# A change to a kernel

A Trainium2 kernel in Tile for eight cores. Each change is traced through the code before it is run; then its result is given, and at the end why.

## The inputs

From the reference program:

~~~python
kernel_name = 'mk_seq_preln_d1_jaxref_r8_508f17'
~~~

The reference program's inputs, by name, type and shape, before any split over the cores:

~~~text
L0_attn_x: bfloat16 [8, 256, 128]
L0_attn_w_attn: bfloat16 [128, 384]
L0_attn_b_attn: bfloat16 [384]
L0_attn_w_proj: bfloat16 [128, 128]
L0_attn_b_proj: bfloat16 [128]
L0_ffn_Wqkv: bfloat16 [6, 128, 3072]
L0_ffn_q_scale: bfloat16 [6, 64]
L0_ffn_k_scale: bfloat16 [6, 64]
L0_ffn_Wo: bfloat16 [6, 1024, 128]
L0_ffn_ln_g: bfloat16 [6, 128]
L0_ffn_ln_b: bfloat16 [6, 128]
L0_ffn_W1: bfloat16 [6, 128, 682]
L0_ffn_b1: bfloat16 [6, 682]
L0_ffn_W2: bfloat16 [6, 341, 128]
L0_ffn_b2: bfloat16 [6, 128]
~~~

## The kernel

This version passes the check below. Parts that the changes do not touch are left out, as marked.

~~~python
import math
import ml_dtypes
import numpy as np
import concourse.bass as bass
from concourse import mybir
F32 = mybir.dt.float32
BF16 = mybir.dt.bfloat16
ALU = mybir.AluOpType
ACTF = mybir.ActivationFunctionType
AX = mybir.AxisListType
L = 6
H = 16
NEG = -1.0e30
LN_SET = "natural_log_exp_and_others"
GELU_SET = "gelu_and_others"
def input_shard_spec():
    return {"L0_attn_x": (("core_a", "core_b", "hbm"), None, None)}
def _consts():
    P = 128
    cols = {}
    parts = []
    pos = 0
    def add(name, arr):
        nonlocal pos
        arr = np.asarray(arr, np.float32).reshape(P, -1)
        cols[name] = (pos, arr.shape[1])
        parts.append(arr)
        pos += arr.shape[1]
# ... lines 29 to 34 left out
    sel = np.zeros((P, L, P))
# ... lines 36 to 72 left out
    add("rot", np.stack([np.tile(x, (4, 1)) for x in tabs], 1))
    return np.concatenate(parts, 1).astype(ml_dtypes.bfloat16), cols
class Buf:
    def __init__(self, make, ptag=None):
        self.make, self.ptag, self._t = make, ptag, None
    @property
    def t(self):
        if self._t is None:
            self._t = self.make()
        return self._t
    def __getitem__(self, k):
        return self.t[k]
class Op:
    __slots__ = ("alts", "eng", "cost", "fn", "deps", "succ", "allocs", "frees", "table", "prio", "bias", "left", "ready", "idx", "end")
class Graph:
    CAP = {"qk": 2, "e": 1, "sc": 4, "m": 1}
    BIAS = 4500
    SLACK = 0
    LAT = {"PE": 210, "ACT": 160, "DVE": 150, "POOL": 170, "DMA": 0}
    def __init__(self):
        self.ops, self.wr, self.rd, self.users = [], {}, {}, {}
        self.bias = 0
    def op(self, alts, r=(), w=(), table=None, ready=0):
        o = Op()
        o.alts, o.table, o.ready = alts, table, ready
        o.eng, o.cost, o.fn = min(alts, key=lambda a: a[1])
        o.bias = self.bias
        o.idx, o.succ, o.allocs, o.frees = len(self.ops), [], [], []
        deps = {}
        for k in r:
            for p in self.wr.get(k, ()):
                deps[p.idx] = p
        for k in w:
            for p in self.wr.get(k, ()):
                deps[p.idx] = p
            for p in self.rd.get(k, ()):
                deps[p.idx] = p
        for k in r:
            self.rd.setdefault(k, []).append(o)
        for k in w:
            if self.rd.get(k):
                self.rd[k] = []
                self.wr[k] = []
            self.wr.setdefault(k, []).append(o)
        deps.pop(o.idx, None)
        o.deps = list(deps.values())
        for b in {k[0] if isinstance(k, tuple) else k for k in list(r) + list(w)}:
            if isinstance(b, Buf) and b.ptag:
                if b not in self.users:
                    o.allocs.append(b)
                self.users[b] = self.users.get(b, [])
                self.users[b].append(o)
        self.ops.append(o)
        return o
# ... lines 127 to 141 left out
        held = {}
# ... lines 143 to 205 left out
def kernel(tc, ins, outs):
# ... lines 207 to 211 left out
    with ExitStack() as st:
        cp = st.enter_context(tc.tile_pool(name="const", bufs=1))
        wk = st.enter_context(tc.tile_pool(name="work", bufs=2))
        pools = {t: st.enter_context(tc.psum_pool(name="ps" + t, bufs=n)) for t, n in Graph.CAP.items()}
        ncol = carr.shape[1]
        ct = cp.tile([128, ncol], BF16, name="ct")
        x_in = cp.tile([128, 2, 128], BF16, name="x_in")
        nc.sync.dma_start(out=x_in[:], in_=ins["L0_attn_x"][0].rearrange("(u p) c -> p u c", p=128))
        wat = cp.tile([128, 384], BF16, name="wat")
# ... lines 221 to 223 left out
        brow = cp.tile([1, 384], BF16, name="brow")
        nc.scalar.dma_start(out=brow[:], in_=ins["L0_attn_b_attn"][:].unsqueeze(0))
        vec = cp.tile([128, 128], BF16, name="vec")
# ... lines 227 to 231 left out
        scl = cp.tile([24, 32], BF16, name="scl")
        nc.scalar.dma_start(out=scl[0:12, :], in_=ins["L0_ffn_q_scale"][:, :].rearrange("l (a f) -> (l a) f", a=2))
        nc.sync.dma_start(out=scl[12:24, :], in_=ins["L0_ffn_k_scale"][:, :].rearrange("l (a f) -> (l a) f", a=2))
        wpr = cp.tile([128, 128], BF16, name="wpr")
        nc.scalar.dma_start(out=wpr[:], in_=ins["L0_attn_w_proj"][:, :])
        nc.sync.dma_start(out=ct[:, c0:ncol], in_=cdram[:, c0:ncol])
        b1m = cp.tile([128, 682], BF16, name="b1m")
        nc.gpsimd.memset(b1m[:], 0.0)
        nc.sync.dma_start(out=b1m[0:6, :], in_=ins["L0_ffn_b1"][:, :])
        wraw = [cp.tile([128, 2048], BF16, name="wraw", tag="wraw", bufs=2) for l in range(L)]
        wv = [cp.tile([128, 1024], BF16, name=f"wv{l}") for l in range(L)]
        wo = [cp.tile([128, 8, 128], BF16, name=f"wo{l}") for l in range(L)]
        w1 = [cp.tile([128, 682], BF16, name=f"w1_{l}") for l in range(L)]
        w2 = [cp.tile([128, 3, 128], BF16, name=f"w2_{l}") for l in range(L)]
        wqk = [cp.tile([128, 2, 4, 2, 128], BF16, name=f"wqk{l}") for l in range(L)]
        for l in range(L):
            nc.gpsimd.memset(w2[l][:, 2, :], 0.0)
        for l in range(L):
            nc.sync.dma_start(out=wraw[l][:], in_=ins["L0_ffn_Wqkv"][l, :, 0:2048])
            nc.sync.dma_start(out=wv[l][:], in_=ins["L0_ffn_Wqkv"][l, :, 2048:3072])
            nc.sync.dma_start(out=wo[l][:], in_=ins["L0_ffn_Wo"][l].rearrange("(c p) o -> p c o", p=128))
            nc.sync.dma_start(out=w1[l][:], in_=ins["L0_ffn_W1"][l])
            nc.sync.dma_start(out=w2[l][0:114, 0:2, :], in_=ins["L0_ffn_W2"][l, 0:228, :].rearrange("(k p) o -> p k o", p=114))
            nc.sync.dma_start(out=w2[l][1:114, 2, :], in_=ins["L0_ffn_W2"][l, 228:341, :])
        def C(name):
            a, n = ccols[name]
            return ct[:, a:a + n]
        ident = C("ident")
        sel = C("sel").rearrange("p (l t) -> p l t", l=L)
        eps = cp.tile([128, 1], F32, name="eps")
        nc.vector.memset(eps[:], 1e-5)
        tiny = cp.tile([128, 1], F32, name="tiny")
        nc.vector.memset(tiny[:], 2.0 ** -60)
        vbuf = [[[cp.tile([128, 8, 65], BF16, name=f"v_{hf}{b}{s}") for s in range(2)] for b in range(2)] for hf in range(2)]
        for hf in range(2):
            for b in range(2):
                for s in range(2):
                    nc.gpsimd.memset(vbuf[hf][b][s][:, :, 64:65], 1.0)
        Rall = cp.tile([128, 2 + 2 * L, H], F32, name="Rall")
        x1T = cp.tile([128, 2, 128], F32, name="x1T")
        mine = cp.tile([128, 2, 128], BF16, name="mine")
        cvec = cp.tile([128, 19], F32, name="cvec")
        gcol = lambda l: cvec[:, l:l + 1]
        bcol = lambda l: cvec[:, 6 + l:7 + l]
        b2col = lambda l: cvec[:, 12 + l:13 + l]
        bpcol = cvec[:, 18:19]
        scol = cp.tile([128, 24], F32, name="scol")
        nscol = cp.tile([128, 24], F32, name="nscol")
        OFF = (0, 114, 227)
        def mm(o, lhsT, rhs, start, stop=True):
            return nc.tensor.matmul(o, lhsT, rhs, start=start, stop=stop, skip_group_check=True)
        def rows(r):
            return slice(32 * r, 32 * r + 32)
        def network(SAFE):
            G = Graph()
            def P_(tag, dt=F32):
                return Buf(lambda: pools[tag].tile([128, 512 if dt == F32 else 1024], dt, name=tag, tag=tag), tag)
            def S_(name, shape, dt=BF16, bufs=2, tag=None):
                return Buf(lambda: wk.tile(shape, dt, name=name, tag=tag or name, bufs=bufs))
            def a_(n, fn, psum=True, ptr=0):
                return ("ACT", (51 if psum else 93) + 0.833 * n + 93 * ptr, fn)
            def d_(n, fn, mode=1, extra=0):
                return ("DVE", 68 + 1.042 * n / mode + extra, fn)
            def p_(n, fn, per=1.89):
                return ("POOL", 139 + per * n, fn)
            def act(n, fn, r, w, psum=True, ptr=0, table=None):
                G.op([a_(n, fn, psum, ptr)], r, w, table)
            def dve(n, fn, r, w, mode=1, extra=0, ready=0):
                G.op([d_(n, fn, mode, extra)], r, w, ready=ready)
            def pool(cost, fn, r, w, ready=0):
                G.op([("POOL", cost, fn)], r, w, ready=ready)
            def pe(cols, n, fn, r, w, ready=0):
                G.op([("PE", 0.5 * cols + 3 * n + 60, fn)], r, w, ready=ready)
            def tt(n, o, x, y, op, r, w):
                G.op([d_(n, lambda: nc.vector.tensor_tensor(o(), x(), y(), op), 2), p_(n, lambda: nc.gpsimd.tensor_tensor(o(), x(), y(), op))], r, w)
            def cpy(n, o, x, r, w, mode=1):
                G.op([d_(n, lambda: nc.vector.tensor_copy(o(), x()), mode), a_(n * (2 if mode == 2 else 1), lambda: nc.scalar.copy(o(), x()))], r, w)
            vp = P_("m", BF16)
            pe(128, 1, lambda: nc.tensor.transpose(vp[:, 0:128], vec[:], ident), [], [vp], ready=5000)
            dve(19, lambda: nc.vector.tensor_copy(cvec[:], vp[:, 0:19]), [vp], ["cvec"])
            sclx = S_("sclx", [24, 4, 32], bufs=1)
            dve(128, lambda: nc.vector.tensor_copy(sclx[:], scl[:, :].unsqueeze(1).to_broadcast([24, 4, 32])), [], [sclx], ready=5000)
            sp = P_("m")
            pe(24, 1, lambda: mm(sp[:, 0:24], sclx[:], ident[0:24, 0:24], True), [sclx], [sp])
            dve(24, lambda: nc.vector.tensor_scalar_mul(scol[:], sp[:, 0:24], 2.0 ** 20), [sp], ["scol"])
            dve(24, lambda: nc.vector.tensor_scalar_mul(nscol[:], sp[:, 0:24], -(2.0 ** 20)), [sp], ["nscol"])
            wq0 = S_("wq0", [128, H, 32], bufs=1)
            wk0 = S_("wk0", [128, H, 32], bufs=1)
            qx = S_("qx", [128, H, 32], bufs=1)
            kx = S_("kx", [128, H, 32], bufs=1)
            vx = S_("vx", [128, 128], bufs=1)
            pool(455, lambda: nc.gpsimd.memset(wq0[:], 0.0), [], [wq0])
            pool(455, lambda: nc.gpsimd.memset(wk0[:], 0.0), [], [wk0])
            pool(135, lambda: nc.gpsimd.memset(vx[:], 0.0), [], [vx])
            hd = lambda a, d=8: a.rearrange("p (h d) -> p h d", d=d)
            dve(128, lambda: nc.vector.tensor_copy(wq0[:, :, 0:8], hd(wat[:, 0:128])), [wq0], [wq0], 4, ready=3500)
# ... lines 328 to 348 left out
                    def f():
                        nc.tensor.transpose(tp[:, 0:128], xn[:], ident)
                        nc.tensor.transpose(tp[:, 128:256], x_in[:, u, :], ident)
# ... lines 352 to 359 left out
                    def proj0(w=w, x_=x_, dst=dst, gp=gp):
                        pt = P_("qk")
                        def f():
                            for j in range(2):
                                g = gp * 2 + j
                                o = pt[:, j * 256:(j + 1) * 256]
                                mm(o, w[:, 4 * g:4 * g + 4, :], xnT[:].rearrange("p u t -> p (u t)"), j == 0)
                                mm(o, x_[:, 4 * g:4 * g + 4, :], C("ext"), False)
                        pe(1024, 4, f, [(xnT, 0), (xnT, 1), w, x_], [pt])
                        dv = lambda: dst[:, 2 * gp:2 * gp + 2, :]
                        sv = lambda: pt[:].rearrange("p (j t) -> p j t", j=2)
                        cpy(512, dv, sv, [pt], [(dst, gp)])
# ... lines 372 to 375 left out
                def val0(u=u):
                    vt = v0[u]
                    pool(71, lambda: nc.gpsimd.memset(vt[:, :, 8:9], 1.0), [], [(vt, 1)])
                    pt = P_("e")
                    def f():
                        mm(pt[:, 0:128], xnT[:, u, :], wat[:, 256:384], True)
                        mm(pt[:, 0:128], sel[:, 0, :], vx[:], False)
                    pe(256, 2, f, [(xnT, u), vx], [pt])
                    dve(128, lambda: nc.vector.tensor_copy(vt[:, :, 0:8], hd(pt[:, 0:128])), [pt], [(vt, 0)])
                val0()
            p0 = {}
            def blk0(tb, sb, a, b, mask, neg):
                scs = [P_("sc") for r in range(4)]
                def f():
                    dg = sb == tb
                    if dg:
                        for r in range(4):
                            mm(scs[r][:].rearrange("p (g t) -> p g t", g=4), ident, C(mask).unsqueeze(1).to_broadcast([128, 4, 128]), True)
                    for g in range(4):
                        for r in range(4):
                            lo, ro = (sb, tb) if a is k0 else (tb, sb)
                            mm(scs[r][:, g * 128:(g + 1) * 128], a[rows(r), g, lo * 128:lo * 128 + 128], b[rows(r), g, ro * 128:ro * 128 + 128], (not dg) and g == 0)
                    if neg is not None:
                        for g in range(4):
                            for r in range(4):
                                mm(scs[r][:, g * 128:(g + 1) * 128], neg[:, r, g:g + 1].to_broadcast([128, 128]), ident, False)
                pe(2048 if sb == tb else 600, 20, f, qk0keys + ([neg] if neg else []), scs)
                return scs
            for tb in range(2):
                G.bias = 0 if tb else G.BIAS
                neg = None
                if SAFE:
                    neg = S_("nm0", [128, 4, 4])
                    mx = [S_("mx0", [128, 4, 4], F32, 4) for _ in range(tb + 1)]
                    for sb in range(tb + 1):
                        scs = blk0(tb, sb, q0, k0, "causalT", None)
                        for r in range(4):
                            dve(512, lambda r=r, m=mx[sb], sc=scs[r]: nc.vector.tensor_reduce(m[:, r, :], sc[:].rearrange("p (g t) -> p g t", g=4), axis=AX.X, op=ALU.max), [scs[r]], [(mx[sb], r)])
                    ks = [(m, r) for m in mx for r in range(4)]
                    if tb:
                        dve(16, lambda mx=mx: nc.vector.tensor_max(mx[0][:], mx[0][:], mx[1][:]), ks, ks[0:4])
                    dve(16, lambda mx=mx, neg=neg: nc.vector.tensor_scalar_mul(neg[:], mx[0][:], -1.0), ks, [neg])
                for sb in range(tb + 1):
                    scs = blk0(tb, sb, k0, q0, "causal", neg)
                    pp = S_(f"p0_{tb}{sb}", [128, 4, 4, 128], bufs=3, tag="P")
                    for r in range(4):
                        act(512, lambda r=r, pp=pp, sc=scs[r]: nc.scalar.activation(pp[:, r, :, :], sc[:].rearrange("p (g t) -> p g t", g=4), ACTF.Exp, scale=1.0 / math.sqrt(8.0)), [scs[r]], [(pp, r)], table="ln")
                    p0[tb, sb] = pp
            for tb in range(2):
                G.bias = 0 if tb else G.BIAS
                def av0(tb=tb):
                    av = P_("sc")
                    avv = lambda: av[:, 0:144].rearrange("p (h d) -> p h d", d=9)
                    rd = []
                    for sb in range(tb + 1):
                        rd += [(p0[tb, sb], r) for r in range(4)] + [(v0[sb], 0), (v0[sb], 1)]
                    def f():
                        first = True
                        for sb in range(tb + 1):
                            for h in range(H):
                                g, r = divmod(h, 4)
                                mm(avv()[:, h, :], p0[tb, sb][:, r, g, :], v0[sb][:, h, :], first)
                                first = False
                    pe(16 * 50 * (tb + 1), 16, f, rd, [av])
                    rc = Rall[:, tb, :]
                    dve(16, lambda: nc.vector.reciprocal(rc, avv()[:, :, 8]), [av], [("R", tb)], 1, 100)
                    at = S_("at0", [128, 128])
                    dve(128, lambda: nc.vector.tensor_tensor(hd(at[:]), avv()[:, :, 0:8], rc.unsqueeze(2).to_broadcast([128, H, 8]), ALU.mult), [av, ("R", tb)], [at])
                    tp = P_("e", BF16)
                    pe(128, 1, lambda: nc.tensor.transpose(tp[:, 0:128], at[:], ident), [at], [tp])
                    aT0 = S_("aT0", [128, 128])
                    dve(128, lambda: nc.vector.tensor_copy(aT0[:], tp[:, 0:128]), [tp], [aT0])
                    yp = P_("m")
                    pe(128, 1, lambda: mm(yp[:, 0:128], wpr[:], aT0[:], True), [aT0], [yp])
                    dve(128, lambda: nc.vector.scalar_tensor_tensor(x1T[:, tb, :], yp[:, 0:128], bpcol, x0T[:, tb, :], ALU.add, ALU.add), [yp, "cvec", (x0T, tb)], [("x1T", tb)], 1, 65)
                av0()
# ... lines 452 to 454 left out
            for l in range(L):
                t1 = cp.tile([128, 2, 2, 256], BF16, name=f"tab1_{l}", tag=f"tab1_{l}")
                t2 = cp.tile([128, 2, 2, 256], BF16, name=f"tab2_{l}", tag=f"tab2_{l}")
                tabs.append((t1, t2))
                for qk in (1, 0):
                    for ab in range(2):
                        j = qk * 12 + l * 2 + ab
                        for t_, c_, nm in ((t1, scol, "t1"), (t2, scol if ab == 0 else nscol, "t2")):
                            o_ = lambda t_=t_, qk=qk, ab=ab: t_[:, qk, ab, :]
                            i_ = lambda nm=nm, qk=qk: rot0[:, 2 * qk + (nm == "t2"), :]
                            G.op([d_(256, lambda o_=o_, i_=i_, c_=c_, j=j: nc.vector.tensor_scalar_mul(o_(), i_(), c_[:, j:j + 1]), 4, 65), ("ACT", 400, lambda o_=o_, i_=i_, c_=c_, j=j: nc.scalar.mul(o_(), i_(), c_[:, j:j + 1])), ("POOL", 600, lambda o_=o_, i_=i_, c_=c_, j=j: nc.gpsimd.tensor_scalar_mul(o_(), i_(), c_[:, j:j + 1]))], ["scol", "nscol"], [(nm, l, qk)], ready=7000)
                if not SAFE:
                    for qk in (1, 0):
                        for ab in range(2):
                            def perm(l=l, qk=qk, ab=ab):
                                src = wraw[l][:, qk * 1024:(qk + 1) * 1024].rearrange("p (g r a f) -> p a g r f", r=4, a=2, f=32)[:, ab]
                                nc.gpsimd.tensor_copy(wqk[l][:, qk, :, ab, :].rearrange("p g (r f) -> p g r f", f=32), src)
                            pool(550, perm, [], [("wqk", l, qk)], ready=9000 + 5000 * l)
            def center_norm(src):
                pt = P_("m")
                sq = S_("lnsq", [128, 128])
                lv = S_("lnlv", [128, 128], F32)
                rs = S_("lnrs", [128, 128], F32)
                pe(128, 1, lambda: mm(pt[:, 0:128], C("center"), src[:], True), [src], [(pt, 0)])
                act(128, lambda: nc.scalar.activation(sq[:], pt[:, 0:128], ACTF.Square), [(pt, 0)], [sq])
                pe(128, 1, lambda: mm(pt[:, 128:256], C("mean"), sq[:], True), [sq], [(pt, 1)])
                act(128, lambda: nc.scalar.activation(lv[:], pt[:, 128:256], ACTF.Ln, bias=eps[:]), [(pt, 1)], [lv], True, 1, "ln")
                act(128, lambda: nc.scalar.activation(rs[:], lv[:], ACTF.Exp, scale=-0.5), [lv], [rs], False, 0, "ln")
                return pt, rs
            def fix_xs(xs, hf, xprev):
                if hf == 0:
                    pool(60, lambda: nc.gpsimd.memset(xs[64:128, 0:1], 0.0), [], [xs])
                else:
                    pool(130, lambda: nc.gpsimd.tensor_copy(xs[64:128, 0:1], xprev[64:128, 127:128]), [xprev], [xs])
            xT, xs = [None, None], [None, None]
            for hf in range(2):
                G.bias = 0 if hf else G.BIAS
                def ln1(hf=hf):
                    b = S_("x1b", [128, 128])
                    pool(150, lambda: nc.gpsimd.tensor_copy(b[:], x1T[:, hf, :]), [("x1T", hf)], [b])
                    xc, rs = center_norm(b)
                    xt = S_("xT", [128, 128], F32, 8)
                    dve(128, lambda: nc.vector.tensor_tensor(xt[:], xc[:, 0:128], rs[:], ALU.mult), [(xc, 0), rs], [xt])
                    s_ = S_("xs", [128, 128], bufs=8)
                    pool(150, lambda: nc.gpsimd.tensor_copy(s_[0:64, :], xt[0:64, :]), [xt], [s_])
                    pool(150, lambda: nc.gpsimd.tensor_copy(s_[64:128, 1:128], xt[64:128, 0:127]), [xt], [s_])
                    fix_xs(s_, hf, xT[0])
                    xT[hf], xs[hf] = xt, s_
                ln1()
            def E(o, s):
                l, hf = o.l, o.hf
                qr = S_("qr", [128, 2, 512], bufs=3)
                sq = S_("sq", [128, 2, 512], bufs=3)
                rt = S_("rt", [128, 2, 2, 256], bufs=6)
                ru = S_("ru", [128, 2, 2, 256], bufs=2)
                p1 = S_("p1", [128, 2, 2, 256])
                p2 = S_("p2", [128, 2, 2, 256])
                rb = S_("rb", [128, 2, 256])
                lv = S_("lvq", [128, 512], F32)
                vt = vbuf[hf][l % 2][s]
                t1, t2 = tabs[l]
                tsl = slice(hf * 128, hf * 128 + 128)
                v4 = lambda a: a.rearrange("p a (g t) -> p a g t", g=2)
                for qk in (1, 0):
                    def half(qk=qk):
                        pt = P_("qk")
                        def f():
                            for ab in range(2):
                                for g in range(2):
                                    c = (ab * 2 + g) * 128
                                    mm(pt[:, c:c + 128], wqk[l][:, qk, 2 * s + g, ab, :], o.xs[:], ab == 0 and g == 0)
                        pe(512, 4, f, [o.xs, ("wqk", l, qk)], [pt])
                        cpy(512, lambda: qr[:, qk, :], lambda: pt[:], [pt], [(qr, qk)])
                        q_ = lambda: qr[:, qk, :]
                        sq_ = lambda: sq[:, qk, :]
                        G.op([a_(512, lambda: nc.scalar.activation(sq_(), q_(), ACTF.Square), False), d_(512, lambda: nc.vector.tensor_tensor(sq_(), q_(), q_(), ALU.mult), 2), p_(512, lambda: nc.gpsimd.tensor_tensor(sq_(), q_(), q_(), ALU.mult))], [(qr, qk)], [(sq, qk)])
                        qv = lambda: qr[:, qk].rearrange("p (a g t) -> p a g t", a=2, g=2)
                        tv = lambda t: t[:, qk, :, tsl].unsqueeze(2).to_broadcast([128, 2, 2, 128])
                        tt(512, lambda: v4(p1[:, qk]), qv, lambda: tv(t1), ALU.mult, [(qr, qk), ("t1", l, qk)], [(p1, qk)])
                        tt(512, lambda: v4(p2[:, qk]), qv, lambda: tv(t2), ALU.mult, [(qr, qk), ("t2", l, qk)], [(p2, qk)])
                        for ab in range(2):
                            tt(256, lambda ab=ab: ru[:, qk, ab, :], lambda ab=ab: p1[:, qk, ab, :], lambda ab=ab: p2[:, qk, 1 - ab, :], ALU.add, [(p1, qk), (p2, qk)], [(ru, qk, ab)])
                    half()
                vp = P_("qk")
                pe(512, 1, lambda: mm(vp[:], o.xs[:], wv[l][:, s * 512:(s + 1) * 512], True), [o.xs], [vp])
                cpy(512, lambda: vt[:, :, 0:64], lambda: vp[:].rearrange("p (h d) -> p h d", d=64), [vp], [("v", hf, l % 2, s)])
                n2 = P_("e")
                def f():
                    for qk in range(2):
                        for ab in range(2):
                            mm(n2[:, qk * 256:qk * 256 + 256], C("blk"), sq[:, qk, ab * 256:ab * 256 + 256], qk == 0 and ab == 0)
                pe(1024, 4, f, [(sq, 0), (sq, 1)], [n2])
                act(512, lambda: nc.scalar.activation(lv[:], n2[:], ACTF.Ln, scale=2.0 ** 40, bias=tiny[:]), [n2], [lv], True, 1, "ln")
                act(512, lambda: nc.scalar.activation(rb[:].rearrange("p a b -> p (a b)"), lv[:], ACTF.Exp, scale=-0.5), [lv], [rb], False, 0, "ln")
                dve(512, lambda: nc.vector.tensor_scalar_min(rb[:], rb[:], 1e12 * 2.0 ** -20), [rb], [rb], 4)
                for qk in range(2):
                    tt(512, lambda qk=qk: rt[:, qk], lambda qk=qk: ru[:, qk], lambda qk=qk: rb[:, qk].unsqueeze(1).to_broadcast([128, 2, 256]), ALU.mult, [rb, (ru, qk, 0), (ru, qk, 1)], [(rt, qk)])
                o.rot[s], o.v[s] = rt, (vt, ("v", hf, l % 2, s))
            def qv_(r, ab, g, t, qk, n=128, o=0):
                return t[rows(r), qk, ab, g * 128 + o:g * 128 + o + n]
            def scores(o, s, rp, qk, mask, nm):
                hf = o.hf
                W = 160 if hf else 128
                rt = o.rot[s]
                pr = o.prev.rot[s] if hf else None
                scs = [P_("sc") for r in range(2)]
                rd = [(rt, 0), (rt, 1)] + ([(pr, 1)] if hf else []) + ([nm] if nm else [])
                def f():
                    for i in range(2):
                        r = 2 * rp + i
                        mm(scs[i][:, 0:2 * W].rearrange("p (g t) -> p g t", g=2), ident, C(mask)[:, 0:W].unsqueeze(1).to_broadcast([128, 2, W]), True)
                        if nm is not None:
                            for g in range(2):
                                nb = nm[:, r, g:g + 1].to_broadcast([128, 128])
                                mm(scs[i][:, g * W:g * W + 128], nb, ident, False)
                                if hf:
                                    mm(scs[i][:, g * W + 128:g * W + 160], nb, ident[:, 0:32], False)
                    for ab in range(2):
                        for g in range(2):
                            for i in range(2):
                                r = 2 * rp + i
                                if qk:
                                    mm(scs[i][:, g * W:g * W + 128], qv_(r, ab, g, rt, 1), qv_(r, ab, g, rt, 0), False)
                                    if hf:
                                        mm(scs[i][:, g * W + 128:g * W + 160], qv_(r, ab, g, pr, 1), qv_(r, ab, g, rt, 0, 32), False)
                                else:
                                    mm(scs[i][:, g * W:g * W + 128], qv_(r, ab, g, rt, 0), qv_(r, ab, g, rt, 1), False)
                                    if hf:
                                        mm(scs[i][:, g * W + 128:g * W + 160], qv_(r, ab, g, rt, 0), qv_(r, ab, g, pr, 1, 32, 96), False)
                pe(4 * W + 4 * (W + 20), 10, f, rd, scs)
                return scs, W
            def M(o, s):
                nm = None
                if SAFE:
                    mx = S_("mx", [128, 4, 2], F32)
                    nm = S_("nm", [128, 4, 2])
                    for rp in range(2):
                        scs, W = scores(o, s, rp, 0, "maskT", None)
                        for i in range(2):
                            dve(2 * W, lambda r=2 * rp + i, sc=scs[i], W=W: nc.vector.tensor_reduce(mx[:, r, :], sc[:, 0:2 * W].rearrange("p (g t) -> p g t", g=2), axis=AX.X, op=ALU.max), [scs[i]], [(mx, 2 * rp + i)])
                    dve(8, lambda: nc.vector.tensor_scalar_mul(nm[:], mx[:], -1.0), [(mx, r) for r in range(4)], [nm])
                P = S_("P", [128, 4, 2, 160], bufs=3)
                for rp in range(2):
                    scs, W = scores(o, s, rp, 1, "mask", nm)
                    for i in range(2):
                        act(2 * W, lambda r=2 * rp + i, sc=scs[i], W=W: nc.scalar.activation(P[:, r, :, 0:W], sc[:, 0:2 * W].rearrange("p (g t) -> p g t", g=2), ACTF.Exp, scale=8.0), [scs[i]], [(P, 2 * rp + i)], table="ln")
                o.P[s] = P
            def T(o, s):
                l, hf = o.l, o.hf
                P, (vt, vk) = o.P[s], o.v[s]
                at = S_("at", [128, 512], bufs=3)
                for rp in range(2):
                    def half(rp=rp):
                        av = P_("sc")
                        avv = lambda: av[:, 0:260].rearrange("p (h d) -> p h d", d=65)
                        def f():
                            for g in range(2):
                                for i in range(2):
                                    r = 2 * rp + i
                                    mm(avv()[:, 2 * g + i, :], P[:, r, g, 0:128], vt[:, 4 * g + r, :], g + i == 0)
                            if hf:
                                for g in range(2):
                                    for i in range(2):
                                        r = 2 * rp + i
                                        mm(avv()[0:32, 2 * g + i, :], P[:, r, g, 128:160], o.prev.v[s][0][:, 4 * g + r, :], False)
                        pe((520 if hf else 260), 8, f, [(P, 2 * rp), (P, 2 * rp + 1), vk] + ([o.prev.v[s][1]] if hf else []), [av])
                        j = 2 + 2 * l + hf
                        rc = Rall[:, j, 8 * s + 4 * rp:8 * s + 4 * rp + 4]
                        dve(4, lambda: nc.vector.reciprocal(rc, avv()[:, :, 64]), [av], [("R", j, s, rp)], 1, 20)
                        ov = lambda: at[:].rearrange("p (g q i d) -> p q g i d", g=2, q=2, i=2)[:, rp]
                        v3 = lambda a: a.rearrange("p (g i) d -> p g i d", g=2)
                        dve(256, lambda: nc.vector.tensor_tensor(ov(), v3(avv()[:, :, 0:64]), v3(rc.unsqueeze(2).to_broadcast([128, 4, 64])), ALU.mult), [av, ("R", j, s, rp)], [(at, rp)])
                    half()
                tp = P_("sc", BF16)
                def f():
                    for i in range(4):
                        nc.tensor.transpose(tp[:, i * 128:(i + 1) * 128], at[:, i * 128:(i + 1) * 128], ident)
                pe(512, 4, f, [(at, 0), (at, 1)], [tp])
                cpy(512, lambda: o.aT[:, 4 * s:4 * s + 4, :], lambda: tp[:, 0:512].rearrange("p (i t) -> p i t", i=4), [tp], [(o.aT, s)], 2)
            def Wst(o):
                l, hf = o.l, o.hf
                y = P_("m")
                def f():
                    for c in range(8):
                        mm(y[:, 0:128], wo[l][:, c, :], o.aT[:, c, :], c == 0)
                pe(1024, 8, f, [(o.aT, 0), (o.aT, 1)], [y])
                x2 = S_("xT", [128, 128], F32, 8)
                s2 = S_("xs", [128, 128], bufs=8)
                dve(128, lambda: nc.vector.tensor_tensor(s2[64:128, 1:128], y[64:128, 0:127], o.x[64:128, 0:127], ALU.add), [y, o.x], [s2])
                dve(128, lambda: nc.vector.tensor_tensor(s2[0:64, :], y[0:64, 0:128], o.x[0:64, :], ALU.add), [y, o.x], [s2])
                dve(128, lambda: nc.vector.tensor_tensor(x2[:], y[:, 0:128], o.x[:], ALU.add), [y, o.x], [x2])
                o.x2 = x2
                fix_xs(s2, hf, o.prev.x2 if hf else None)
                xc, rs = center_norm(s2)
                xn = S_("xnf", [128, 128])
                xg = S_("xg", [128, 128])
                dve(128, lambda: nc.vector.tensor_tensor(xn[:], xc[:, 0:128], rs[:], ALU.mult), [(xc, 0), rs], [xn])
                dve(128, lambda: nc.vector.tensor_scalar(xg[:], xn[:], gcol(l), bcol(l), ALU.mult, ALU.add), [xn, "cvec"], [xg], 4, 130)
                o.xg, o.rs = xg, rs
            def Fst(o):
                l, hf, last = o.l, o.hf, o.l == L - 1
                tk = ("tab", l, hf)
                ga, aa = P_("e"), P_("sc")
                G.op([("ACT", 1283, lambda: nc.scalar.preload_act_table_set(GELU_SET))], [o.rs], [tk, (ga, 1), (aa, 1)], table="load")
                for which, pt in ((1, ga), (0, aa)):
                    def f(pt=pt, which=which):
                        for k in range(3):
                            c = which * 341 + OFF[k]
                            w = pt[0:114, k * 128:(k + 1) * 128]
                            mm(w, w1[l][:, c:c + 114], o.xg[:], k == 0)
                            mm(w, b1m[:, c:c + 114], sel[:, l, :], False)
                    pe(768, 6, f, [o.xg], [pt])
                gl = S_("gl", [128, 384])
                hh = S_("hh", [128, 384])
                def f():
                    nc.scalar.activation(gl[0:114, :], ga[0:114, 0:384], ACTF.Gelu)
                    nc.scalar.preload_act_table_set(LN_SET)
                G.op([("ACT", 371 + 1283, f)], [ga, tk], [gl], table="gelu")
                dve(384, lambda: nc.vector.tensor_tensor(hh[0:114, :], aa[0:114, 0:384], gl[0:114, :], ALU.mult), [aa, gl], [hh])
                y = P_("m")
                def f2():
                    for k in range(3):
                        mm(y[:, 0:128], w2[l][0:114, k, :], hh[0:114, k * 128:(k + 1) * 128], k == 0)
                pe(384, 3, f2, [hh], [y])
                b2 = b2col(l)
                x3 = S_("xT", [128, 128], F32, 8)
                s3 = None
                x2 = o.x2
                if not last:
                    s3 = S_("xs", [128, 128], bufs=8)
                    dve(128, lambda: nc.vector.scalar_tensor_tensor(s3[64:128, 1:128], y[64:128, 0:127], b2[64:128], x2[64:128, 0:127], ALU.add, ALU.add), [y, x2], [s3], 1, 65)
                    dve(128, lambda: nc.vector.scalar_tensor_tensor(s3[0:64, :], y[0:64, 0:128], b2[0:64], x2[0:64, :], ALU.add, ALU.add), [y, x2], [s3], 1, 65)
                dve(128, lambda: nc.vector.scalar_tensor_tensor(x3[:], y[:, 0:128], b2, x2[:], ALU.add, ALU.add), [y, x2], [x3], 1, 65)
                if not last:
                    fix_xs(s3, hf, o.prev.x3 if hf else None)
                o.x3, o.xs3 = x3, s3
            class Half:
                pass
            def half(l, hf, x, xs_, prev):
                o = Half()
                o.l, o.hf, o.x, o.xs, o.prev = l, hf, x, xs_, prev
                o.rot, o.v, o.P = [None] * 2, [None] * 2, [None] * 2
                o.aT = S_("aT", [128, 8, 128], bufs=3)
                G.bias = 0 if hf else G.BIAS
                for s in range(2):
                    E(o, s)
                for s in range(2):
                    M(o, s)
                    T(o, s)
                Wst(o)
                Fst(o)
                G.bias = 0
                return o
            for l in range(L):
                A = half(l, 0, xT[0], xs[0], None)
                B = half(l, 1, xT[1], xs[1], A)
                xT, xs = [A.x3, B.x3], [A.xs3, B.xs3]
            for hf in range(2):
                def fin(hf=hf):
                    fb = S_("fb", [128, 128])
                    dve(128, lambda: nc.vector.tensor_tensor(fb[:], xT[hf][:], x1T[:, hf, :], ALU.add), [xT[hf], ("x1T", hf)], [fb])
                    tp = P_("e", BF16)
                    pe(128, 1, lambda: nc.tensor.transpose(tp[:, 0:128], fb[:], ident), [fb], [tp])
                    dve(128, lambda: nc.vector.tensor_copy(mine[:, hf, :], tp[:, 0:128]), [tp], [("mine", hf)])
                fin()
            nc.scalar.preload_act_table_set(LN_SET)
            with tc.manual_schedule(engines={mybir.EngineType.PE, mybir.EngineType.Activation, mybir.EngineType.DVE, mybir.EngineType.Pool}):
                for _, o in G.schedule():
                    o.fn()
            print("MODEL", G.t_end)
        network(False)
        every = cp.tile([128, 8, 256], BF16, name="every")
        mv2 = mine[:].rearrange("p u c -> p (u c)")
        with tc.collective(replica_groups=[list(range(8))], shared_outs=[every[:]], sems=1) as cc:
            (recv,) = cc.sems
            cc.remote_dma_broadcast_einops(every[:], mv2, remote_sem=recv, repeat="R p f -> S p R f")
            cc.wait_inc(recv, 16, acquire=[every[:]])
        nc.sync.dma_start(out=out.rearrange("b (u p) c -> p b u c", p=128), in_=every[:].rearrange("p b (u c) -> p b u c", u=2))
~~~

## The check

Each version is built for the chip and then run in the instruction-level simulator with its race detector on. The run must end, and the outputs must be finite and agree with the reference within bounds. A version can fail by a data race, a semaphore race, a deadlock, NaN or inf, wrong values, a read of memory that it has not written, or a refusal by the build. The simulator fills memory that was never written with NaN and refuses most reads of bytes that still belong to an earlier tile. Tile gives a tile its slot at its first write; tiles of one tag take their slots in the order in which the code first writes them, while other ready work may be reordered; a deadlock over slots is found when the kernel is built.

## Change 1, to the kernel above

~~~diff
--- before.py
+++ after.py
@@ -267,6 +267,8 @@
             for b in range(2):
                 for s in range(2):
                     nc.gpsimd.memset(vbuf[hf][b][s][:, :, 64:65], 1.0)
+        pbuf = [cp.tile([128, 4, 2, 256], BF16, name=f"pb{i}") for i in range(3)]
+        pcount = [0]
         Rall = cp.tile([128, 2 + 2 * L, H], F32, name="Rall")
         x1T = cp.tile([128, 2, 128], F32, name="x1T")
         mine = cp.tile([128, 2, 128], BF16, name="mine")
@@ -275,6 +277,7 @@
         bcol = lambda l: cvec[:, 6 + l:7 + l]
         b2col = lambda l: cvec[:, 12 + l:13 + l]
         bpcol = cvec[:, 18:19]
+        bbf = cp.tile([128, 6], BF16, name="bbf")
         scol = cp.tile([128, 24], F32, name="scol")
         nscol = cp.tile([128, 24], F32, name="nscol")
         OFF = (0, 114, 227)
@@ -309,6 +312,7 @@
             vp = P_("m", BF16)
             pe(128, 1, lambda: nc.tensor.transpose(vp[:, 0:128], vec[:], ident), [], [vp], ready=5000)
             dve(19, lambda: nc.vector.tensor_copy(cvec[:], vp[:, 0:19]), [vp], ["cvec"])
+            dve(6, lambda: nc.vector.tensor_copy(bbf[:], vp[:, 6:12]), [vp], ["bbf"])
             sclx = S_("sclx", [24, 4, 32], bufs=1)
             dve(128, lambda: nc.vector.tensor_copy(sclx[:], scl[:, :].unsqueeze(1).to_broadcast([24, 4, 32])), [], [sclx], ready=5000)
             sp = P_("m")
@@ -417,9 +421,10 @@
                     dve(16, lambda mx=mx, neg=neg: nc.vector.tensor_scalar_mul(neg[:], mx[0][:], -1.0), ks, [neg])
                 for sb in range(tb + 1):
                     scs = blk0(tb, sb, k0, q0, "causal", neg)
-                    pp = S_(f"p0_{tb}{sb}", [128, 4, 4, 128], bufs=3, tag="P")
+                    pi = tb + sb
+                    pp = pbuf[pi][:].rearrange("p r g t -> p (r g t)").rearrange("p (r g t) -> p r g t", r=4, g=4)
                     for r in range(4):
-                        act(512, lambda r=r, pp=pp, sc=scs[r]: nc.scalar.activation(pp[:, r, :, :], sc[:].rearrange("p (g t) -> p g t", g=4), ACTF.Exp, scale=1.0 / math.sqrt(8.0)), [scs[r]], [(pp, r)], table="ln")
+                        act(512, lambda r=r, pp=pp, sc=scs[r]: nc.scalar.activation(pp[:, r], sc[:].rearrange("p (g t) -> p g t", g=4), ACTF.Exp, scale=1.0 / math.sqrt(8.0)), [scs[r]], [(("P", pi), r)], table="ln")
                     p0[tb, sb] = pp
             for tb in range(2):
                 G.bias = 0 if tb else G.BIAS
@@ -428,7 +433,7 @@
                     avv = lambda: av[:, 0:144].rearrange("p (h d) -> p h d", d=9)
                     rd = []
                     for sb in range(tb + 1):
-                        rd += [(p0[tb, sb], r) for r in range(4)] + [(v0[sb], 0), (v0[sb], 1)]
+                        rd += [(("P", tb + sb), r) for r in range(4)] + [(v0[sb], 0), (v0[sb], 1)]
                     def f():
                         first = True
                         for sb in range(tb + 1):
@@ -475,17 +480,19 @@
                 sq = S_("lnsq", [128, 128])
                 lv = S_("lnlv", [128, 128], F32)
                 rs = S_("lnrs", [128, 128], F32)
-                pe(128, 1, lambda: mm(pt[:, 0:128], C("center"), src[:], True), [src], [(pt, 0)])
+                pe(128, 1, lambda: mm(pt[:, 0:128], C("center"), src[:], True), [src, (src, "c")], [(pt, 0)])
                 act(128, lambda: nc.scalar.activation(sq[:], pt[:, 0:128], ACTF.Square), [(pt, 0)], [sq])
                 pe(128, 1, lambda: mm(pt[:, 128:256], C("mean"), sq[:], True), [sq], [(pt, 1)])
                 act(128, lambda: nc.scalar.activation(lv[:], pt[:, 128:256], ACTF.Ln, bias=eps[:]), [(pt, 1)], [lv], True, 1, "ln")
                 act(128, lambda: nc.scalar.activation(rs[:], lv[:], ACTF.Exp, scale=-0.5), [lv], [rs], False, 0, "ln")
                 return pt, rs
-            def fix_xs(xs, hf, xprev):
+            def fix_xs(xs, hf, xprev, after):
                 if hf == 0:
-                    pool(60, lambda: nc.gpsimd.memset(xs[64:128, 0:1], 0.0), [], [xs])
+                    pool(30, lambda: nc.gpsimd.memset(xs[64:128, 0:1], 0.0), [after], [(xs, "c")])
                 else:
-                    pool(130, lambda: nc.gpsimd.tensor_copy(xs[64:128, 0:1], xprev[64:128, 127:128]), [xprev], [xs])
+                    pool(130, lambda: nc.gpsimd.tensor_copy(xs[64:128, 0:1], xprev[64:128, 127:128]), [xprev, after], [(xs, "c")])
+            for pi in range(3):
+                pool(1000, lambda pi=pi: nc.gpsimd.memset(pbuf[pi][:, :, :, 128:256], 0.0), [], [(("P", pi), r) for r in range(4)])
             xT, xs = [None, None], [None, None]
             for hf in range(2):
                 G.bias = 0 if hf else G.BIAS
@@ -498,7 +505,7 @@
                     s_ = S_("xs", [128, 128], bufs=8)
                     pool(150, lambda: nc.gpsimd.tensor_copy(s_[0:64, :], xt[0:64, :]), [xt], [s_])
                     pool(150, lambda: nc.gpsimd.tensor_copy(s_[64:128, 1:128], xt[64:128, 0:127]), [xt], [s_])
-                    fix_xs(s_, hf, xT[0])
+                    fix_xs(s_, hf, xT[0], ("x1T", hf))
                     xT[hf], xs[hf] = xt, s_
                 ln1()
             def E(o, s):
@@ -523,7 +530,7 @@
                                 for g in range(2):
                                     c = (ab * 2 + g) * 128
                                     mm(pt[:, c:c + 128], wqk[l][:, qk, 2 * s + g, ab, :], o.xs[:], ab == 0 and g == 0)
-                        pe(512, 4, f, [o.xs, ("wqk", l, qk)], [pt])
+                        pe(512, 4, f, [o.xs, (o.xs, "c"), ("wqk", l, qk)], [pt])
                         cpy(512, lambda: qr[:, qk, :], lambda: pt[:], [pt], [(qr, qk)])
                         q_ = lambda: qr[:, qk, :]
                         sq_ = lambda: sq[:, qk, :]
@@ -536,7 +543,7 @@
                             tt(256, lambda ab=ab: ru[:, qk, ab, :], lambda ab=ab: p1[:, qk, ab, :], lambda ab=ab: p2[:, qk, 1 - ab, :], ALU.add, [(p1, qk), (p2, qk)], [(ru, qk, ab)])
                     half()
                 vp = P_("qk")
-                pe(512, 1, lambda: mm(vp[:], o.xs[:], wv[l][:, s * 512:(s + 1) * 512], True), [o.xs], [vp])
+                pe(512, 1, lambda: mm(vp[:], o.xs[:], wv[l][:, s * 512:(s + 1) * 512], True), [o.xs, (o.xs, "c")], [vp])
                 cpy(512, lambda: vt[:, :, 0:64], lambda: vp[:].rearrange("p (h d) -> p h d", d=64), [vp], [("v", hf, l % 2, s)])
                 n2 = P_("e")
                 def f():
@@ -584,6 +591,7 @@
                 pe(4 * W + 4 * (W + 20), 10, f, rd, scs)
                 return scs, W
             def M(o, s):
+                hf = o.hf
                 nm = None
                 if SAFE:
                     mx = S_("mx", [128, 4, 2], F32)
@@ -593,15 +601,21 @@
                         for i in range(2):
                             dve(2 * W, lambda r=2 * rp + i, sc=scs[i], W=W: nc.vector.tensor_reduce(mx[:, r, :], sc[:, 0:2 * W].rearrange("p (g t) -> p g t", g=2), axis=AX.X, op=ALU.max), [scs[i]], [(mx, 2 * rp + i)])
                     dve(8, lambda: nc.vector.tensor_scalar_mul(nm[:], mx[:], -1.0), [(mx, r) for r in range(4)], [nm])
-                P = S_("P", [128, 4, 2, 160], bufs=3)
+                pi = pcount[0] % 3 if hf else None
+                if hf:
+                    pcount[0] += 1
+                    P, pk = pbuf[pi], ("P", pi)
+                else:
+                    P = S_("PA", [128, 4, 2, 128], bufs=2)
+                    pk = P
                 for rp in range(2):
                     scs, W = scores(o, s, rp, 1, "mask", nm)
                     for i in range(2):
-                        act(2 * W, lambda r=2 * rp + i, sc=scs[i], W=W: nc.scalar.activation(P[:, r, :, 0:W], sc[:, 0:2 * W].rearrange("p (g t) -> p g t", g=2), ACTF.Exp, scale=8.0), [scs[i]], [(P, 2 * rp + i)], table="ln")
-                o.P[s] = P
+                        act(2 * W, lambda r=2 * rp + i, sc=scs[i], W=W: nc.scalar.activation(P[:, r, :, 0:W], sc[:, 0:2 * W].rearrange("p (g t) -> p g t", g=2), ACTF.Exp, scale=8.0), [scs[i]], [(pk, 2 * rp + i)], table="ln")
+                o.P[s] = P, pk
             def T(o, s):
                 l, hf = o.l, o.hf
-                P, (vt, vk) = o.P[s], o.v[s]
+                (P, pk), (vt, vk) = o.P[s], o.v[s]
                 at = S_("at", [128, 512], bufs=3)
                 for rp in range(2):
                     def half(rp=rp):
@@ -616,8 +630,8 @@
                                 for g in range(2):
                                     for i in range(2):
                                         r = 2 * rp + i
-                                        mm(avv()[0:32, 2 * g + i, :], P[:, r, g, 128:160], o.prev.v[s][0][:, 4 * g + r, :], False)
-                        pe((520 if hf else 260), 8, f, [(P, 2 * rp), (P, 2 * rp + 1), vk] + ([o.prev.v[s][1]] if hf else []), [av])
+                                        mm(avv()[:, 2 * g + i, :], P[:, r, g, 128:256], o.prev.v[s][0][:, 4 * g + r, :], False)
+                        pe((520 if hf else 260), 8, f, [(pk, 2 * rp), (pk, 2 * rp + 1), vk] + ([o.prev.v[s][1]] if hf else []), [av])
                         j = 2 + 2 * l + hf
                         rc = Rall[:, j, 8 * s + 4 * rp:8 * s + 4 * rp + 4]
                         dve(4, lambda: nc.vector.reciprocal(rc, avv()[:, :, 64]), [av], [("R", j, s, rp)], 1, 20)
@@ -644,13 +658,11 @@
                 dve(128, lambda: nc.vector.tensor_tensor(s2[0:64, :], y[0:64, 0:128], o.x[0:64, :], ALU.add), [y, o.x], [s2])
                 dve(128, lambda: nc.vector.tensor_tensor(x2[:], y[:, 0:128], o.x[:], ALU.add), [y, o.x], [x2])
                 o.x2 = x2
-                fix_xs(s2, hf, o.prev.x2 if hf else None)
+                fix_xs(s2, hf, o.prev.x2 if hf else None, (o.aT, 0))
                 xc, rs = center_norm(s2)
                 xn = S_("xnf", [128, 128])
-                xg = S_("xg", [128, 128])
-                dve(128, lambda: nc.vector.tensor_tensor(xn[:], xc[:, 0:128], rs[:], ALU.mult), [(xc, 0), rs], [xn])
-                dve(128, lambda: nc.vector.tensor_scalar(xg[:], xn[:], gcol(l), bcol(l), ALU.mult, ALU.add), [xn, "cvec"], [xg], 4, 130)
-                o.xg, o.rs = xg, rs
+                dve(128, lambda: nc.vector.scalar_tensor_tensor(xn[:], xc[:, 0:128], gcol(l), rs[:], ALU.mult, ALU.mult), [(xc, 0), rs, "cvec"], [xn], 1, 65)
+                o.xg, o.rs = xn, rs
             def Fst(o):
                 l, hf, last = o.l, o.hf, o.l == L - 1
                 tk = ("tab", l, hf)
@@ -661,16 +673,22 @@
                         for k in range(3):
                             c = which * 341 + OFF[k]
                             w = pt[0:114, k * 128:(k + 1) * 128]
-                            mm(w, w1[l][:, c:c + 114], o.xg[:], k == 0)
-                            mm(w, b1m[:, c:c + 114], sel[:, l, :], False)
-                    pe(768, 6, f, [o.xg], [pt])
+                            mm(w, b1m[:, c:c + 114], sel[:, l, :], k == 0)
+                            mm(w, w1[l][:, c:c + 114], bbf[:, l:l + 1].to_broadcast([128, 128]), False)
+                    pe(768, 6, f, ["bbf", (pt, 1)], [(pt, 0)])
+                for which, pt in ((1, ga), (0, aa)):
+                    def f(pt=pt, which=which):
+                        for k in range(3):
+                            c = which * 341 + OFF[k]
+                            mm(pt[0:114, k * 128:(k + 1) * 128], w1[l][:, c:c + 114], o.xg[:], False)
+                    pe(384, 3, f, [o.xg], [(pt, 0)])
                 gl = S_("gl", [128, 384])
                 hh = S_("hh", [128, 384])
                 def f():
                     nc.scalar.activation(gl[0:114, :], ga[0:114, 0:384], ACTF.Gelu)
                     nc.scalar.preload_act_table_set(LN_SET)
-                G.op([("ACT", 371 + 1283, f)], [ga, tk], [gl], table="gelu")
-                dve(384, lambda: nc.vector.tensor_tensor(hh[0:114, :], aa[0:114, 0:384], gl[0:114, :], ALU.mult), [aa, gl], [hh])
+                G.op([("ACT", 371 + 1283, f)], [(ga, 0), tk], [gl], table="gelu")
+                dve(384, lambda: nc.vector.tensor_tensor(hh[0:114, :], aa[0:114, 0:384], gl[0:114, :], ALU.mult), [(aa, 0), gl], [hh])
                 y = P_("m")
                 def f2():
                     for k in range(3):
@@ -686,7 +704,7 @@
                     dve(128, lambda: nc.vector.scalar_tensor_tensor(s3[0:64, :], y[0:64, 0:128], b2[0:64], x2[0:64, :], ALU.add, ALU.add), [y, x2], [s3], 1, 65)
                 dve(128, lambda: nc.vector.scalar_tensor_tensor(x3[:], y[:, 0:128], b2, x2[:], ALU.add, ALU.add), [y, x2], [x3], 1, 65)
                 if not last:
-                    fix_xs(s3, hf, o.prev.x3 if hf else None)
+                    fix_xs(s3, hf, o.prev.x3 if hf else None, x2)
                 o.x3, o.xs3 = x3, s3
             class Half:
                 pass
@@ -723,7 +741,7 @@
                     o.fn()
             print("MODEL", G.t_end)
         network(False)
-        every = cp.tile([128, 8, 256], BF16, name="every")
+        every = cp.tile([128, 8, 256], BF16, name="every", tag="wraw", bufs=2)
         mv2 = mine[:].rearrange("p u c -> p (u c)")
         with tc.collective(replica_groups=[list(range(8))], shared_outs=[every[:]], sems=1) as cc:
             (recv,) = cc.sems
~~~

### Trace

1. The hunks in order.
   - `pbuf`: three persistent tiles [128,4,2,256] BF16, plus the counter `pcount`.
   - `bbf`: [128,6] BF16, copied from `vp[:, 6:12]`.
   - First attention: exp output goes to a flat view of `pbuf[tb+sb]`, keyed `(("P", pi), r)`. `av0` reads the same keys.
   - `center_norm`: adds the read key `(src, "c")`.
   - `fix_xs`: writes `(xs, "c")` and takes an ordering read `after`.
   - New memset of `pbuf` columns 128:256.
   - `E`: reads `(o.xs, "c")` in both projections.
   - `M`: half 0 uses the new tag `PA`, half 1 rotates through `pbuf`.
   - `T`: the second matmul covers all 128 output rows.
   - `Wst`: one fused op replaces the two that built `xg`.
   - `Fst`: bias matmuls come first, with beta carried through `w1`.
   - `every`: takes tag `wraw`.

2. Space. One `pbuf` tile is 4·2·256·2 = 4096 B, so three take 12288 B. The old tag `P` had three slots of 4·4·128·2 = 4096 B, so that is level. `PA` adds 2·2048 B. `xg` gives back 512 B and the separate `every` 8·256·2 = 4096 B. Growth is negative apart from the 12 B of `bbf` and padding.

3. `bbf`. Does column l hold beta of layer l? `bcol` is `cvec[:, 6 + l:7 + l]`, and `cvec` copies `vp[:, 0:19]`, so `vp[:, 6:12]` gives the six betas in the same order. The read starts at byte 12 of a BF16 PSUM tile, which is aligned to its element. The new copy is a graph user of `vp`, so the tile counts it before `sp` takes the single "m" slot.

4. First attention through `pbuf`. The pairs (0,0), (1,0), (1,1) give pi = 0, 1, 2, with no collision. The view flattens 2048 elements and splits them as 4·4·128. Row r covers elements 512r to 512r+511, exactly `pbuf[pi][:, r]`, so the key matches the bytes. `av0` reads all four r of each pi it uses. The key `(("P", pi), r)` has first part `("P", pi)`, a tuple and not a `Buf`, so the slot bookkeeping skips it. Closed by `rd += [(("P", tb + sb), r) for r in range(4)]`.

5. The memset and the wider AV matmul. Could columns 160:256 hold old layer-0 probabilities or be cleared too early?
   - The memset lists all four keys as writes, and `op` makes it depend on the recorded readers, the `av0` matmuls. The reader list is then cleared and `wr` becomes [memset].
   - The first half-1 exp on each pi depends on the memset and writes `0:W` with W = 160.
   - Half-1 calls give pi = 0,1 (layer 0), 2,0 (layer 1), 1,2 (layer 2), and end at 1,2 in layer 5. From the fourth call an exp waits on the preceding `T` readers of that key.
   - No later line writes columns 160:256, since half 0 uses `PA`. They stay zero.

6. Values of the wider matmul. `P[:, r, g, 128:256]` is 128 keys by 128 queries, with columns 32 to 127 zero. Rows 32 to 127 of the output therefore get zero times a finite V, and rows 0 to 31 get the old sum. All 65 columns of `o.prev.v` are written: 64 by the copy, one by the memset of 1.0. The first matmul with `g + i == 0` cleared the bank's bits, and the four local writes set them for every column used, so the previous-half matmul adds. The Trainium skill's PSUM page states that add-or-overwrite rule.

7. `PA`. Half 0 has W = 128, the exp writes the full [128,2,128] slice for each r, and `T` reads `0:128`. s = 0 and s = 1 take the two slots, and the next layer's first write needs s3, which follows both `T` calls. The slots are free by then.

8. `fix_xs`. Column 0 of partitions 64:128 now has its own key. Does each reader of an `xs` buffer list it? The readers are `center_norm` (`[src, (src, "c")]`), the q/k projection and the V projection; all name it. The other writers cover `[0:64, :]` and `[64:128, 1:128]`, disjoint bytes. For half 1 the source `xprev` stays a read key.

9. Early slots for `xs`. The memset may now be the first write of s2, after `(o.aT, 0)`, or of s3, after `x2`. Four tiles are made per layer and there are eight slots, so a new tile replaces one about two layers old. A deadlock over `xs` would need all eight slots held by tiles still in use. The bias is 4500, but the body of `schedule` is left out, so its exact order is not settled. The printed edges give no cycle: the `after` reads keep the early write within its own stage.

10. `Wst`. The op computes (xc·gamma)·rs, with xc in PSUM, rs in SBUF and an fp32 [128,1] scalar. That is one PSUM tensor, and every operand starts at partition 0. The Vector rules on the PSUM page allow it.

11. `Fst` accumulation. Pass one on each bank: k = 0 `b1m` with start clears the bank's bits over the quadrants of 114 rows and writes columns 0:128; the beta matmul adds there. For k = 1 and 2 the `b1m` matmul finds clear bits and overwrites, then beta adds. Pass two adds `w1` times xn without start on all 384 columns. Order: both passes write `(pt, 0)`, so the second depends on the first, and Gelu and the product read `(ga, 0)` and `(aa, 0)`, which have both as writers. `w1ᵀ(xn·g) + w1ᵀ·beta + b1` equals the old value up to rounding. The broadcast `bbf[:, l:l + 1]` has step 0 in the free dimension with one row per partition, an ordinary moving pattern.

12. Does the bias pass start on an unallocated bank, or hang? It reads `(pt, 1)`, written by the table-load op that reserves ga and aa. That op needs only `o.rs`. xn needs xc and rs and runs on the Vector engine, so nothing between the load and Gelu waits for another ACT op. No cycle.

13. `every` in a `wraw` slot. Six `wraw` tiles pass through two slots and `every` is the seventh, of equal size. The last local readers are the `perm` copies of layers 4 and 5, which feed wqk and precede `mine`. Could a faster peer write while a slow core still reads `wraw`? `shared_outs=[every[:]]` hands the buffer to the collective, whose ready signals the peers wait for; the local release orders the slot before that. The output DMA follows `cc.wait_inc(recv, 16, acquire=[every[:]])`.

14. Weighing. No certain fault was found. The riskiest new access is the remote write into the recycled `wraw` slot, closed by the `shared_outs` declaration; next is the read of columns 160:256, closed by the memset that writes all four `("P", pi)` keys. A remaining chance lies with slot order in the unprinted `schedule`. The forecast is that the version passes.

Verdict before the run: it passes the check (chance of passing: 86 in 100).

### Result

The version passed the check.

## Why change 1 passed

A near version deadlocked:

~~~text
concourse.bass_interp.DeadlockException: Deadlock detected!
Tile xs_284 (needed by I-285, InstMemset from kernel.py::491) is waiting for a slot of tag 'xs' (without tag= or offset=, a tile's tag is its name) of pool 'work' (bufs=8); all of that tag's slots are held by xs_268, xs_270, xs_272, xs_274, xs_276, xs_278, xs_280, xs_282.
Tile wraw_137 (needed by I-189, InstDMACopy from kernel.py::250) is waiting for a slot of tag 'wraw' (without tag= or offset=, a tile's tag is its name) of pool 'const' (bufs=2); all of that tag's slots are held by wraw_135, wraw_136.
If the tiles on a line above must be live at the same time, raise bufs= for their tag or give some of them another tag.
[cut]
~~~

From that version to this one:

~~~diff
--- before.py
+++ after.py
@@ -487,9 +487,9 @@
                 act(128, lambda: nc.scalar.activation(rs[:], lv[:], ACTF.Exp, scale=-0.5), [lv], [rs], False, 0, "ln")
                 return pt, rs
-            def fix_xs(xs, hf, xprev):
+            def fix_xs(xs, hf, xprev, after):
                 if hf == 0:
-                    pool(30, lambda: nc.gpsimd.memset(xs[64:128, 0:1], 0.0), [], [(xs, "c")])
+                    pool(30, lambda: nc.gpsimd.memset(xs[64:128, 0:1], 0.0), [after], [(xs, "c")])
                 else:
-                    pool(130, lambda: nc.gpsimd.tensor_copy(xs[64:128, 0:1], xprev[64:128, 127:128]), [xprev], [(xs, "c")])
+                    pool(130, lambda: nc.gpsimd.tensor_copy(xs[64:128, 0:1], xprev[64:128, 127:128]), [xprev, after], [(xs, "c")])
             for pi in range(3):
                 pool(1000, lambda pi=pi: nc.gpsimd.memset(pbuf[pi][:, :, :, 128:256], 0.0), [], [(("P", pi), r) for r in range(4)])
@@ -506,5 +506,5 @@
                     pool(150, lambda: nc.gpsimd.tensor_copy(s_[0:64, :], xt[0:64, :]), [xt], [s_])
                     pool(150, lambda: nc.gpsimd.tensor_copy(s_[64:128, 1:128], xt[64:128, 0:127]), [xt], [s_])
-                    fix_xs(s_, hf, xT[0])
+                    fix_xs(s_, hf, xT[0], ("x1T", hf))
                     xT[hf], xs[hf] = xt, s_
                 ln1()
@@ -659,5 +659,5 @@
                 dve(128, lambda: nc.vector.tensor_tensor(x2[:], y[:, 0:128], o.x[:], ALU.add), [y, o.x], [x2])
                 o.x2 = x2
-                fix_xs(s2, hf, o.prev.x2 if hf else None)
+                fix_xs(s2, hf, o.prev.x2 if hf else None, (o.aT, 0))
                 xc, rs = center_norm(s2)
                 xn = S_("xnf", [128, 128])
@@ -705,5 +705,5 @@
                 dve(128, lambda: nc.vector.scalar_tensor_tensor(x3[:], y[:, 0:128], b2, x2[:], ALU.add, ALU.add), [y, x2], [x3], 1, 65)
                 if not last:
-                    fix_xs(s3, hf, o.prev.x3 if hf else None)
+                    fix_xs(s3, hf, o.prev.x3 if hf else None, x2)
                 o.x3, o.xs3 = x3, s3
             class Half:
~~~

The easiest break is over the eight slots of tag `xs`. In the old kernel the half-0 memset wrote key `xs`, and `for p in self.wr.get(k, ())` tied it to the earlier writers of that same buffer, so it never wrote first. The change gives it the key `(xs, "c")`, which has no earlier writer. The edge must come from elsewhere, and `[after], [(xs, "c")]` supplies it: `("x1T", hf)`, `(o.aT, 0)` or `x2`, each produced shortly before the buffer's own stage.

The near version has `[], [(xs, "c")]`. All 12 half-0 memsets (1 in `ln1`, 6 in `Wst`, 5 in `Fst`) then have no predecessor in the graph and can be placed early on Pool. The message fits this: `xs_284`, needed by an `InstMemset`, waits while eight `xs` tiles hold all the slots. Likely these are tiles of later stages whose readers cannot run, and Pool stays stuck at the memset. The `perm` copies, also Pool work, then cannot free `wraw`, which fits the second line of the message.

The rule comes from the check's text and the message: a tile takes its slot at its first write, and a deadlock over slots is found at the build. The lines of `schedule` are left out, so the exact early order is inferred.

On a chip. No chip run of this version is shown, and a pass in the simulator leaves that open.

The trace in hindsight. The forecast was right. Step 9 decided it: it saw that the memset may become the first write and that the `after` reads keep it close to its own stage. It did not work out that without them 12 memsets would have no predecessor, and step 14 ranked the recycled `wraw` slot and columns 160:256 above this risk.

The phrase "within its own stage" in step 9 is loose: `(o.aT, 0)` is written in `T(o, 0)` and `x2` in `Wst`, so the memset can still come somewhat before the stage that fills the rest of its buffer.

Steps 9 and 14 left the order to the unprinted `schedule`; the pass settles that this order does not deadlock. It also settles in the simulator the doubts on `every`, the zero columns and the two-pass `Fst` sums.

To carry over. When one write of a pooled tile is split off under its own dependency key, check what still holds it back: if it becomes an unordered first write, it can take slots of its tag long before its stage.
